# A change to a kernel

A Trainium2 kernel in raw Bass. Each change is traced through the code before it is run; then its result is given, and at the end why.

## The inputs

From the reference program:

~~~python
kernel_name = 'mk_gnn_preln_d4_gnn_r32_d9e126'
~~~

The reference program's inputs, by name, type and shape:

~~~text
x: float32 [3125, 16]
src: int32 [100000]
dst: int32 [100000]
edge_attr_16: float32 [100000, 16]
edge_type_8: int32 [100000]
edge_weight: float32 [100000]
L0_gnn_edge_emb: float32 [8, 256]
L0_gnn_w_ih: float32 [48, 16]
L0_gnn_w_hh: float32 [48, 16]
L0_gnn_b_ih: float32 [48]
L0_gnn_b_hh: float32 [48]
L1_gnn_W_msg: float32 [16, 256]
L1_gnn_b_msg: float32 [256]
L1_gnn_W_attn: float32 [16, 256]
L1_gnn_b_attn: float32 [256]
L2_gnn_w0: float32 [16, 128]
L2_gnn_b0: float32 [128]
L2_gnn_w1: float32 [128, 128]
L2_gnn_b1: float32 [128]
L2_gnn_w2: float32 [128, 128]
L2_gnn_b2: float32 [128]
L2_gnn_w3: float32 [128, 16]
L2_gnn_b3: float32 [16]
L3_gnn_W1: float32 [64, 32]
L3_gnn_b1: float32 [64]
L3_gnn_W2: float32 [16, 64]
L3_gnn_b2: float32 [16]
~~~

## The kernel

This version passes the check below. Parts that the changes do not touch are left out, as marked.

~~~python
from contextlib import ExitStack
import concourse.bass as bass
from concourse import mybir
ALU = mybir.AluOpType
ACT = mybir.ActivationFunctionType
AX = mybir.AxisListType
F32 = mybir.dt.float32
I32 = mybir.dt.int32
BF16 = mybir.dt.bfloat16
FP16 = mybir.dt.float16
P = 128
N, E, D = 3125, 100000, 16
NB = -(-N // P)
NP = NB * P
TAIL = N - (NB - 1) * P
EP, EC = P, 784
MAIN, REST = E // P, E % P
NX = NB + 1
NS = 8
SC = EC // NS
TB = 8
NT = -(-2 * ((E + NB * (2 * P - 1)) // (2 * P)) // (2 * TB)) * 2 * TB
SLOTS = NT * P
IT = NT // (2 * TB)
ONE, FIELDS, REC = 16, 17, 24
WGT, SRC, TIX, LO, SRCC, KEY, LOE, NF = range(8)
# ... lines 27 to 31 left out
KP = len(PARTS) * K17
BT = 8
# ... lines 34 to 39 left out
AHEAD = 4
class Net:
    pass
def makers(nc, ctx, stage):
    def sb(name, shape, dt=F32):
        return ctx.enter_context(nc.sbuf_tensor(f"{stage}_{name}", shape, dt))
    def ps(name, shape, dt=F32):
        return ctx.enter_context(nc.psum_tensor(f"{stage}_{name}", shape, dt))
    def sem(name):
        made = nc.alloc_semaphore(f"{stage}_{name}")
        ctx.callback(PAST.append, made)
        return made
    return sb, ps, sem
# ... lines 53 to 60 left out
        sb, ps, sem = makers(nc, ctx, "rec")
        dst_i, src_i, typ_i, tmp_i = (sb(n, [EP, EC], I32) for n in ("dst_i", "src_i", "typ_i", "tmp_i"))
# ... lines 63 to 76 left out
        block = ctx.enter_context(nc.Block())
# ... lines 78 to 179 left out
        sb, ps, sem = makers(nc, ctx, "hist")
        hot_lo = sb("hot_lo", [EP, 2, NS // 2, P, 2], BF16)
        hot_hi = sb("hot_hi", [EP, 2, NS // 2, NX, 2], BF16)
# ... lines 183 to 189 left out
        counted, step, mm = sem("counted"), sem("step"), sem("mm")
        block = ctx.enter_context(nc.Block())
# ... lines 192 to 261 left out
        sb, ps, sem = makers(nc, ctx, "rank")
        pair = lambda n: [sem(n + "0"), sem(n + "1")]
        key_row, hi_row = sb("key_row", [EP, 2, NS, EP]), sb("hi_row", [NX, 2, NS, EP])
        hot_lo = sb("hot_lo", [EP, 2, NS // 2, P, 2], BF16)
        hot_hi = sb("hot_hi", [EP, 2, NS // 2, NX, 2], BF16)
# ... lines 267 to 274 left out
        hots, looked, counted = pair("hots"), pair("looked"), pair("counted")
        state, at_row, rec_in, sent = pair("state"), pair("at_row"), pair("rec_in"), pair("sent")
        chain, seeded, loads = sem("chain"), sem("seeded"), sem("loads")
# ... lines 278 to 281 left out
        block = ctx.enter_context(nc.Block())
        @block.sync
        def _(sp):
            with sp.Fori(0, turns) as i:
                for h in range(2):
                    sp.wait_ge(row_used[h], i + 1)
                    sp.dma_start(key_row[:, h], key_rows[bass.ds(2 * i + h, 1)].to_broadcast([EP, NS, EP])).then_inc(row_in[h], 16)
                    sp.dma_start(hi_row[:, h], hi_rows[bass.ds(2 * i + h, 1)].to_broadcast([NX, NS, EP])).then_inc(row_in[h], 16)
# ... lines 290 to 385 left out
        sb, ps, sem = makers(nc, ctx, "wts")
        zeroed, loaded, marks, step, all_in, spread = sem("zeroed"), sem("loaded"), sem("marks"), sem("step"), sem("all_in"), sem("spread")
        w_all, w_part = sb("w_all", [K17, 512]), sb("w_part", [K17, 3, 512], BF16)
        chan, row_i, row_f = sb("chan", [3 * D, 256]), sb("row_i", [3 * D, 1], I32), sb("row_f", [3 * D, 1])
        block = ctx.enter_context(nc.Block())
# ... lines 391 to 410 left out
        def _(pool):
            pool.iota(chan[:, :], pattern=[[1, D], [0, D]], base=0, channel_multiplier=0,
                      allow_small_or_imprecise_dtypes=True).then_inc(marks, 1)
            pool.iota(row_i[:, :], pattern=[[0, 1]], base=0, channel_multiplier=1).then_inc(marks, 1)
# ... lines 415 to 454 left out
        sb, ps, sem = makers(nc, ctx, "bt")
        iota, past = sb("iota", [NB, NT2]), sb("past", [NB, 2, NT2], BF16)
# ... lines 457 to 460 left out
        iota_s, mark_s, past_s, used, step, saved, row_in, ended = map(sem, names)
        block = ctx.enter_context(nc.Block())
        @block.gpsimd
        def _(pool):
            pool.iota(iota[:, :], pattern=[[1, NT2]], base=0, channel_multiplier=0,
                      allow_small_or_imprecise_dtypes=True).then_inc(iota_s, 1)
        @block.sync
        def _(sp):
            with nc.allow_non_contiguous_dma(reason="the ends of 625 buckets, turned"):
                sp.dma_start(m.ends_dram.rearrange("(s b) -> b s", b=NB), m.ends[:, :]).then_inc(saved, 16)
            sp.wait_ge(saved, 16)
            sp.dma_start(row[:, :], m.ends_dram[None, :]).then_inc(row_in, 16)
# ... lines 473 to 511 left out
    total = NT2 // BT
    with ExitStack() as ctx:
        sb, ps, sem = makers(nc, ctx, "adj")
        rec, fld = sb("rec", [P, NT2, 2]), sb("fld", [P, 5, NT2], BF16)
        rest = sb("rest", [P, NT2])
        iota, zeros = sb("iota", [P, P, 2], BF16), sb("zeros", [P, 512])
        now = sb("now", [P, 2, 5, BT], BF16)
        hot, near = sb("hot", [P, 2, BT // 2, P, 2], BF16), sb("near", [P, 2, BT // 2, P, 2], BF16)
        heavy = sb("heavy", [P, 2, 3, BT // 2, P, 2], BF16)
        whole = sb("whole", [P, GROUPS, 512])
        sums = ps("sums", [P, 8 * 512])
        names = ("rec_in", "step", "now_s", "near_s", "hot_s", "done", "evac", "copied", "cleared", "ready")
        rec_in, step, now_s, near_s, hot_s, done, evac, copied, cleared, ready = map(sem, names)
        saved = [sem(f"saved{k}") for k in range(GROUPS)]
        block = ctx.enter_context(nc.Block())
# ... lines 527 to 558 left out
            def spread(h, k):
                return now[:, h, k, :].rearrange("q (a t) -> q a t", t=2)[:, :, None, :].to_broadcast(wide)
# ... lines 561 to 573 left out
        def _(pool):
            with pool.Fori(0, total) as n:
                count = pool.value_load(m.table[0:1, bass.ds(n, 1), BT:BT + 1].rearrange("o n t -> o (n t)"), min_val=1, max_val=8 * NB)
                pool.wait_ge(evac, count)
                pool.sem_inc(ready, 1)
# ... lines 579 to 616 left out
        sb, ps, sem = makers(nc, ctx, stage)
        mean, var, sq, eps = sb("mean", [P, NB]), sb("var", [P, NB]), sb("sq", [P, NB, D]), sb("eps", [P, 1])
        step, var_s, root_s = sem("step"), sem("var_s"), sem("root_s")
        block = ctx.enter_context(nc.Block())
        wide = [P, NB, D]
# ... lines 622 to 640 left out
        def _(act):
            act.wait_ge(var_s, 2)
            nc.scalar.activation(var[:, :], var[:, :], ACT.Sqrt, bias=eps[:, 0:1], scale=1.0 / D).then_inc(root_s, 1)
def type_table(nc, m):
    with ExitStack() as ctx:
        sb, ps, sem = makers(nc, ctx, "typ")
        turned = ps("turned", [D, NP])
        turned_s, rows_s, one = sem("turned_s"), sem("rows_s"), sem("one")
        block = ctx.enter_context(nc.Block())
        @block.tensor
        def _(pe):
            for b in range(NB):
                last = nc.tensor.transpose(turned[:, b * P:(b + 1) * P], m.h[:, b, :], m.ident[:, :])
            last.then_inc(turned_s, 1)
        @block.scalar
        def _(act):
            act.wait_ge(one, 1)
            act.wait_ge(turned_s, 1)
            nc.scalar.copy(m.ht[0:D, :], turned[:, :]).then_inc(rows_s, 1)
        @block.vector
        def _(dve):
            nc.vector.memset(m.ht[:, :], 1.0).then_inc(one, 1)
    with ExitStack() as ctx:
        sb, ps, sem = makers(nc, ctx, "tab")
        table, prod = ps("table", [P, NP]), sb("prod", [P, NP])
        made, out_s, saved = sem("made"), sem("out_s"), sem("saved")
        block = ctx.enter_context(nc.Block())
        @block.tensor
        def _(pe):
            for b in range(NB):
                last = nc.tensor.matmul(table[:, b * P:(b + 1) * P], m.ht[0:D, b * P:(b + 1) * P], m.emb[:, :], start=True,
                                        stop=True, skip_group_check=True)
            last.then_inc(made, 1)
        @block.scalar
        def _(act):
            act.wait_ge(made, 1)
            nc.scalar.copy(prod[:, :], table[:, :]).then_inc(out_s, 1)
        @block.sync
        def _(sp):
            sp.wait_ge(out_s, 1)
            sp.dma_start(m.typed.rearrange("(b q t) d -> q b (t d)", q=P, t=8),
                         prod[:, :].rearrange("q (b c) -> q b c", b=NB)).then_inc(saved, 16)
            sp.wait_ge(saved, 16)
# ... lines 684 to 686 left out
    _, values = nc.values_load_multi_w_load_instructions(m.pair[0:1, bass.ds(pair, n)], engines=[engine], min_val=0, max_val=NB - 1,
                                                         skip_runtime_bounds_check_because=COUNTED)
# ... lines 689 to 693 left out
        last = nc.tensor.matmul(ap[:, c:c + w], m.zero_row[0:1, 0:rows], m.zero_row[0:1, 0:w], start=True, stop=True,
                                skip_group_check=True)
    return last
def middle(nc, m):
    part, groups, DEEP = NT // 8, NT // TB, 24
    turns, wide = NT // 32, 32 * NB
    with ExitStack() as ctx:
        sb, ps, sem = makers(nc, ctx, "mid")
        idx, ring = sb("idx", [P, NT], I32), sb("ring", [P, DEEP, TB, 2 * D])
        rec, split3 = sb("rec", [P, 2, TB, REC]), sb("split3", [P, 2, TB, KP], BF16)
        rest, out = sb("rest", [P, TB, K17]), sb("out", [KP, 2, TB * P], BF16)
        hot_d, hot_s = sb("hot_d", [P, 2, TB, P]), sb("hot_s", [P, 2, TB // 2, P, 2], BF16)
        iota = sb("iota", [P, P, 2], BF16)
        src_i, hi_i, lo_i = (sb(n, [P, NT], I32) for n in ("src_i", "hi_i", "lo_i"))
        real, hi, hot, lo = sb("real", [P, NT]), sb("hi", [P, NT]), sb("hot", [P, NT, NB], BF16), sb("lo", [P, NT], BF16)
# ... lines 709 to 711 left out
        row_n, run, first, off = (sb(n, [NB, NB]) for n in ("row_n", "run", "first", "off"))
# ... lines 713 to 717 left out
        tally, small, shared, sums = ps("tally", [part, 512]), ps("small", [NB, 512]), ps("shared", [P, 512]), ps("sums", [P, 512])
# ... lines 719 to 729 left out
        gathered = [sem(f"gathered{k}") for k in range(4)]
        with ExitStack() as phase:
            load_sb, _, _ = makers(nc, phase, "midl")
            parts = load_sb("parts", [P, 2, part // 2, REC])
# ... lines 734 to 738 left out
        block = ctx.enter_context(nc.Block())
# ... lines 740 to 742 left out
        slot = m.fields
# ... lines 744 to 822 left out
            def link(ins):
                c[0] = c[0] + 1
                ins.then_inc(chain, 1)
                dve.wait_ge(chain, c[0])
# ... lines 827 to 1005 left out
        sb, ps, sem = makers(nc, ctx, "gru")
# ... lines 1007 to 1009 left out
        block = ctx.enter_context(nc.Block())
        @block.tensor
        def _(pe):
            for b in range(NB):
                last = nc.tensor.transpose(turned[:, b * P:(b + 1) * P], m.sums[:, b, 0:D], m.ident[:, :])
            last.then_inc(turned_s, 1)
        @block.vector
        def _(dve):
            nc.vector.memset(mt[:, :], 1.0).then_inc(one, 1)
            dve.wait_ge(one, 1)
            dve.wait_ge(turned_s, 1)
            nc.vector.tensor_copy(mt[0:D, :], turned[:, :]).then_inc(one, 1)
    with ExitStack() as ctx:
        sb, ps, sem = makers(nc, ctx, "gat")
# ... lines 1024 to 1026 left out
        made, act_s, step = sem("made"), sem("act_s"), sem("step")
        block = ctx.enter_context(nc.Block())
# ... lines 1029 to 1069 left out
HB = 4
W40 = D + 3 * D // 2
HT = NT // HB
class Turn:
    def __init__(self, i, p, period):
        self.i, self.p, self.period = i, p, period
        self.n = i * period + p
    def mod(self, k):
        return self.p % k
    def div(self, k):
        return self.i * (self.period // k) + self.p // k
    def plus(self, d):
        return Turn(self.i, self.p + d, self.period)
# ... lines 1083 to 1100 left out
def inside(n, total=HT):
    return not isinstance(n, int) or 0 <= n < total
def wait(eng, sem, value):
    if not isinstance(value, int) or value > 0:
        eng.wait_ge(sem, value)
# ... lines 1106 to 1108 left out
def gather(pool, table, idx, ring, idx_s, gathered, freed, tiles, turns):
# ... lines 1110 to 1117 left out
def attention_rows(nc, m):
    with ExitStack() as ctx:
        sb, ps, sem = makers(nc, ctx, "ar")
        row, rest = sb("row", [P, NB, W40]), sb("rest", [P, NB, D])
        step, saved = sem("step"), sem("saved")
        parts = row[:, :, :].bitcast(BF16)[:, :, 2 * D:2 * W40]
        block = ctx.enter_context(nc.Block())
        @block.vector
        def _(dve):
            nc.vector.tensor_copy(row[:, :, 0:D], m.h[:, :, :])
            split(nc, dve, step, m.h[:, :, :], rest[:, :, :], [parts[:, :, k * D:(k + 1) * D] for k in range(3)])
        @block.sync
        def _(sp):
            sp.wait_ge(step, 4)
            sp.dma_start(m.node40.rearrange("(b q) d -> q b d", q=P), row[:, :, :]).then_inc(saved, 16)
            sp.wait_ge(saved, 16)
# ... lines 1134 to 1141 left out
def segment_max(nc, m):
    with ExitStack() as ctx:
        sb, ps, sem = makers(nc, ctx, "mx")
        idx, ring = sb("idx", [P, NT], I32), sb("ring", [P, AHEAD, HB, W40])
        src_t, src_w = sb("src_t", [3 * D, 2, 512], BF16), sb("src_w", [P, 2, 512])
        feat, far, hot = sb("feat", [KP, 2, 512], BF16), sb("far", [P, 2, 512]), sb("hot", [P, 2, HB, P])
        logit, run, run_e = sb("logit", [P, 2, 512]), sb("run", [P, 2, 2, 512]), sb("run_e", [P, 2, HB, 256])
        src_ps, wide, net = ps("src_ps", [3 * D, 512], BF16), ps("wide", [P, 2, 512]), ps("net", [P, 2, 512])
        back, best = [ps("back0", [P, 2, 256]), ps("back1", [P, 2, 256])], ps("best", [P, 2, 256])
        gathered, loaded = [sem(f"gathered{k}") for k in range(AHEAD)], [sem("loaded0"), sem("loaded1")]
# ... lines 1152 to 1155 left out
        block = ctx.enter_context(nc.Block())
# ... lines 1157 to 1168 left out
        def _(pool):
            gather(pool, m.node40, idx, ring, idx_s, gathered, held, HB, HT)
        @block.vector
        def _(dve):
# ... lines 1173 to 1179 left out
            def turn(q, h):
# ... lines 1181 to 1200 left out
        def _(act):
            def sources(r):
                act.wait_ge(src_s, r.n + 1)
                nc.scalar.copy(src_t[:, r.mod(2)], src_ps[:, :]).then_inc(src_t_s, 1)
                nc.scalar.copy(m.held[:, bass.ds(r.n * HB, HB), :], ring[:, r.mod(AHEAD), :, 0:D]).then_inc(held, 1)
# ... lines 1206 to 1209 left out
            def turn(r):
# ... lines 1211 to 1221 left out
        def _(pe):
            def sources(r):
                slot = r.mod(AHEAD)
# ... lines 1225 to 1242 left out
            def turn(r):
# ... lines 1244 to 1269 left out
        sb, ps, sem = makers(nc, ctx, "spt")
        step = sem("step")
        block = ctx.enter_context(nc.Block())
# ... lines 1273 to 1281 left out
def soft_sums(nc, m):
    turns, sets = NT // 2, 3
    period, last_ones = 12, (NT // 2) % 12
    with ExitStack() as ctx:
        sb, ps, sem = makers(nc, ctx, "sm")
        feat, low = sb("feat", [KP, 2, 512], BF16), sb("low", [P, 2, 512], FP16)
        hot_t, hot = sb("hot_t", [P, 2, 512], BF16), sb("hot", [P, 2, HB, P])
        both = sb("both", [P, 2, 2, 2, 256])
# ... lines 1290 to 1292 left out
        sums = [ps(f"sums{k}", [P, 512]) for k in range(2)]
# ... lines 1294 to 1298 left out
        block = ctx.enter_context(nc.Block())
# ... lines 1300 to 1317 left out
        def _(pool):
            pool.wait_ge(order_in, 32)
            for t in range(NT):
                pool.indirect_dma_start(m.slots2, bass.IndirectOffsetOnAxis(ap=row2[:, t:t + 1], axis=0),
                                        rec2[:, t, :], None).then_inc(m.ordered, 16)
        @block.vector
        def _(dve):
# ... lines 1325 to 1332 left out
            def enter(r):
                k = r.mod(sets)
                wide = [P, 2, 2 * D, D]
# ... lines 1336 to 1345 left out
            def add(r):
# ... lines 1347 to 1350 left out
                wait(dve, kept, r.n)
                nc.vector.tensor_tensor(row, row, sums[r.mod(2)][:, :], ALU.add).then_inc(kept, 1)
            def turn(r):
# ... lines 1354 to 1373 left out
        def _(act):
            def turn(r):
                act.wait_ge(tops_s, r.n + 1)
                wait(act, sums_s, r.n - 1)
                nc.scalar.activation(both[:, r.mod(2), :, 0, :], net_a[r.mod(sets)][:, :, :], ACT.Exp).then_inc(exp_s, 1)
            rounds(act, turns, period, last_ones, turn)
        @block.tensor
        def _(pe):
            values = []
            def network(r):
                k, h = r.mod(sets), r.mod(4) // 2
                if r.mod(2) == 0:
                    pe.wait_ge(loaded[h], (r.div(4) + 1) * 32)
                wait(pe, both_s, r.n - sets + 1)
# ... lines 1388 to 1393 left out
            def top(r, b):
                k, h = r.mod(sets), r.mod(4) // 2
                if r.mod(2) == 0:
                    pe.wait_ge(hot_t_s, r.div(2) + 1)
# ... lines 1398 to 1405 left out
            def spread(r):
                h = r.mod(4) // 2
                if r.mod(2) == 0:
                    pe.wait_ge(hot_s, r.div(2) + 1)
                pe.wait_ge(both_s, r.n + 1)
                wait(pe, kept, r.n - 1)
# ... lines 1412 to 1415 left out
            def turn(r):
# ... lines 1417 to 1425 left out
            first = blocks_of(nc, m, mybir.EngineType.PE, 0, 2)
# ... lines 1427 to 1433 left out
def attend(nc, m):
    with ExitStack() as ctx:
        sb, ps, sem = makers(nc, ctx, "att")
        half = NB // 2 + 1
        none, total = sb("none", [P, half, 256]), sb("total", [P, NB, D])
        step = sem("step")
        block = ctx.enter_context(nc.Block())
        @block.gpsimd
        def _(pool):
            pool.wait_ge(m.ordered, 16 * NT)
        @block.vector
        def _(dve):
            c = [0]
            def link(ins):
                c[0] = c[0] + 1
                ins.then_inc(step, 1)
                dve.wait_ge(step, c[0])
            for b in (slice(0, half), slice(half, NB)):
                den, num = m.acc[:, b, 0:256], m.acc[:, b, 256:512]
                now = none[:, 0:b.stop - b.start, :]
# ... lines 1454 to 1458 left out
            nc.vector.tensor_tensor(m.x[:, :, :], m.x[:, :, :], total[:, :, :], ALU.add).then_inc(step, 1)
def convolve(nc, m, stage, layer, width):
    with ExitStack() as ctx:
        sb, ps, sem = makers(nc, ctx, stage)
        sums = ps("sums", [width, NP])
        made, done = sem("made"), sem("done")
        block = ctx.enter_context(nc.Block())
        @block.sync
        def _(sp):
            for s in range(RING, NB):
                load_strip(nc, m, sp, NB * layer + s)
        @block.vector
        def _(dve):
            dve.wait_ge(made, 1)
            nc.vector.tensor_tensor(m.agg[0:width, :], sums[:, :], m.dinv_row[0:width, :], ALU.mult).then_inc(done, 1)
        @block.tensor
        def _(pe):
            for b in range(NB):
                nc.tensor.matmul(sums[:, b * P:(b + 1) * P], m.g[:, b, 0:width], m.twice[:, :], start=b % 4 == 0, stop=False,
                                 skip_group_check=True)
# ... lines 1479 to 1488 left out
def dense(nc, m, stage, k):
    with ExitStack() as ctx:
        sb, ps, sem = makers(nc, ctx, stage)
        out = ps("out", [P, NP])
        made, done = sem("made"), sem("done")
        block = ctx.enter_context(nc.Block())
        @block.tensor
        def _(pe):
            for c in range(0, NP, 512):
                w = min(512, NP - c)
                last = nc.tensor.matmul(out[:, c:c + w], m.conv_w[k][:, :], m.agg[0:D, c:c + w], start=True, stop=True)
            last.then_inc(made, 1)
        @block.scalar
        def _(act):
            act.wait_ge(made, 1)
            nc.scalar.activation(m.hidden[:, :], out[:, :], ACT.Relu, bias=m.conv_b[k][:, 0:1]).then_inc(done, 1)
def project(nc, m, stage, k, width, activate):
    with ExitStack() as ctx:
        sb, ps, sem = makers(nc, ctx, stage)
        out = ps("out", [P, NB, width])
        made, scaled, ready = sem("made"), sem("scaled"), sem("ready")
        block = ctx.enter_context(nc.Block())
        @block.scalar
        def _(act):
            if activate:
                nc.scalar.activation(m.hidden[:, :], m.agg[:, :], ACT.Relu, bias=m.conv_b[k - 1][:, 0:1]).then_inc(ready, 1)
        @block.tensor
        def _(pe):
            if activate:
                pe.wait_ge(ready, 1)
            for b in range(NB):
                last = nc.tensor.matmul(out[:, b, :], m.hidden[:, b * P:(b + 1) * P], m.conv_w[k][:, :], start=True, stop=True,
                                        skip_group_check=True)
            last.then_inc(made, 1)
        @block.vector
        def _(dve):
            dve.wait_ge(made, 1)
            nc.vector.tensor_tensor(m.g[:, :, 0:width], out[:, :, :], m.dinv[:, :, None].to_broadcast([P, NB, width]),
                                    ALU.mult).then_inc(scaled, 1)
        @block.sync
        def _(sp):
            for s in range(RING):
                load_strip(nc, m, sp, NB * k + s)
def close_convolutions(nc, m):
    with ExitStack() as ctx:
        sb, ps, sem = makers(nc, ctx, "clo")
        out = ps("out", [P, 512])
        ready, made, done = sem("ready"), sem("made"), sem("done")
        block = ctx.enter_context(nc.Block())
        @block.scalar
        def _(act):
            nc.scalar.activation(m.hidden[0:D, :], m.agg[0:D, :], ACT.Identity, bias=m.conv_b[3][:, 0:1]).then_inc(ready, 1)
        @block.tensor
        def _(pe):
            pe.wait_ge(ready, 1)
            for b in range(NB):
                last = nc.tensor.transpose(out[:, b * D:(b + 1) * D], m.hidden[0:D, b * P:(b + 1) * P], m.ident[0:D, 0:D])
            last.then_inc(made, 1)
        @block.vector
        def _(dve):
            dve.wait_ge(made, 1)
            nc.vector.tensor_tensor(m.x[:, :, :], m.x[:, :, :], out[:, 0:NB * D].rearrange("q (b d) -> q b d", d=D),
                                    ALU.add).then_inc(done, 1)
def node_factors(nc, m):
    with ExitStack() as ctx:
        sb, ps, sem = makers(nc, ctx, "nf")
        saved, loaded, scaled = sem("saved"), sem("loaded"), sem("scaled")
        block = ctx.enter_context(nc.Block())
        @block.vector
        def _(dve):
            nc.vector.tensor_scalar(m.twice[:, :], m.ident[:, :], 2.0, None, ALU.mult).then_inc(scaled, 1)
            nc.vector.tensor_tensor(m.g[:, :, 0:D], m.h[:, :, :], m.dinv[:, :, None].to_broadcast([P, NB, D]), ALU.mult).then_inc(scaled, 1)
# ... lines 1561 to 1570 left out
HW = D + 4
def sheaf_rows(nc, m):
    with ExitStack() as ctx:
        sb, ps, sem = makers(nc, ctx, "shr")
        wide, rest = sb("wide", [P, NB, HW]), sb("rest", [P, NB, HW])
        filled, step, saved = sem("filled"), sem("step"), sem("saved")
        block = ctx.enter_context(nc.Block())
        @block.vector
        def _(dve):
            nc.vector.memset(wide[:, :, :], 0.0).then_inc(filled, 1)
            dve.wait_ge(filled, 1)
            nc.vector.tensor_copy(wide[:, :, 0:D], m.h[:, :, :]).then_inc(filled, 1)
            nc.vector.tensor_copy(wide[:, :, D], m.dis[:, :]).then_inc(filled, 1)
            dve.wait_ge(filled, 3)
            split(nc, dve, step, wide[:, :, :], rest[:, :, :], [m.wide3[:, :, k, :] for k in range(3)])
        @block.sync
        def _(sp):
            sp.wait_ge(filled, 3)
            sp.dma_start(m.node20.rearrange("(b q) d -> q b d", q=P), wide[:, :, :]).then_inc(saved, 16)
            sp.wait_ge(saved, 16)
def sheaf_messages(nc, m):
    total = NT // TB
# ... lines 1593 to 1617 stand in the diff
            def load(q, h):
                n = 2 * q + h
                wait(sp, hot_t_s, n - 1)
                sp.dma_start(low[:, h], low_rows[bass.ds(n, 1)].to_broadcast([P, TB * P])).then_inc(loaded[h], 16)
            batches(sp, total, 3, 1, load)
        @block.vector
        def _(dve):
            def far_hots(r):
                n, q, h = r.n, r.div(2), r.mod(2)
# ... lines 1627 to 1647 stand in the diff
                def link(ins):
                    c[0] = c[0] + 1
                    ins.then_inc(chain, 1)
# ... lines 1651 to 1666 stand in the diff
                    link(nc.vector.tensor_reduce(dot[:, :, :], sq[:, :, :, :], AX.X, ALU.add))
                    link(nc.vector.scalar_tensor_tensor(msg[:, :, :, :].rearrange("q t a d -> q (t a) d"),
# ... lines 1669 to 1700 stand in the diff
                act.wait_ge(et_s, n + 1)
                nc.scalar.copy(ends_t[:, :], et_ps[:, :]).then_inc(ends_t_s, 1)
                for half in range(2):
# ... lines 1704 to 1727 stand in the diff
                        for part in range(3):
                            last = nc.tensor.matmul(xd[:, j, :], hot_t[:, j * P:(j + 1) * P],
                                                    m.wide3[:, bass.ds(b, 1), part, :].rearrange("q o c -> q (o c)"), start=part == 0,
# ... lines 1731 to 1736 stand in the diff
                    last = nc.tensor.transpose(et_ps[:, j * P:(j + 1) * P], ends[:, h, j, :, :].rearrange("q a d -> q (a d)"), m.ident[:, :])
                last.then_inc(et_s, 1)
            def network(n):
                pe.wait_ge(ends_t_s, n + 1)
                for c in range(0, TB * P, 512):
                    nc.tensor.matmul(hid_ps[:, c:c + 512], m.mlp1[:, :], ends_t[:, c:c + 512], start=True, stop=True).then_inc(hp_s, 1)
# ... lines 1743 to 1765 stand in the diff
                    turned_ends(n + 1, 1 - h)
                if inside(n - 1, total):
                    spread(n - 1, 1 - h)
                if inside(n + 1, total):
                    network(n + 1)
                if inside(n + 2, total):
                    far_ends(q + 1, h)
# ... lines 1773 to 1778 stand in the diff
            far_ends(0, 1)
# ... lines 1780 to 1836 stand in the diff
        done, saved = sem("done"), sem("saved")
        block = ctx.enter_context(nc.Block())
        @block.vector
        def _(dve):
            nc.vector.scalar_tensor_tensor(m.x[:, :, :].rearrange("q b d -> q (b d)"), m.h[:, :, :].rearrange("q b d -> q (b d)"), 0.0,
                                           m.x[:, :, :].rearrange("q b d -> q (b d)"), ALU.max, ALU.add).then_inc(done, 1)
        @block.sync
        def _(sp):
            sp.wait_ge(done, 1)
            sp.dma_start(out[0:(NB - 1) * P, :].rearrange("(b q) d -> q b d", q=P), m.x[:, 0:NB - 1, :]).then_inc(saved, 16)
            sp.dma_start(out[(NB - 1) * P:N, :], m.x[0:TAIL, NB - 1, :]).then_inc(saved, 16)
            sp.wait_ge(saved, 32)
# ... lines 1849 to 1852 left out
def build(nc, a, out):
    PAST.clear()
# ... lines 1855 to 1863 left out
    m.typed, m.node20 = dram("typed", [NP * 8, D]), dram("node20", [NP, HW])
    m.slots2, m.base2, m.ends_dram = dram("slots2", [SLOTS2 + SLOTS, 2]), dram("base2", [NT * NB]), dram("ends_dram", [NB * NB])
    m.near, m.rec2_dram = dram("near", [NB, P, ROW]), dram("rec2_dram", [P, NT, 2])
    m.row2_dram = nc.dram_tensor("row2_dram", [P, NT], I32).ap()
    m.dinv_dram = dram("dinv_dram", [NP])
    with ExitStack() as ctx:
        def on(scope):
            return lambda name, shape, dt=F32: scope.enter_context(nc.sbuf_tensor(name, shape, dt))
        sb = on(ctx)
        m.pool_passed, m.pe_passed = ctx.enter_context(nc.semaphore("pool_passed")), ctx.enter_context(nc.semaphore("pe_passed"))
        m.ordered = ctx.enter_context(nc.semaphore("ordered"))
        m.fields = sb("fields", [P, NT, NF])
        m.ident_bf, m.widen, m.w6 = sb("ident_bf", [P, P], BF16), sb("widen", [3 * D, 256], BF16), sb("w6", [KP, 512], BF16)
        m.ident, m.below, m.above = (sb(n, [P, P]) for n in ("ident", "below", "above"))
        m.iota_row, m.iota_col = sb("iota_row", [P, P]), sb("iota_col", [P, 1])
        m.zero_row = sb("zero_row", [1, 512])
        m.pair = sb("pair", [1, NT // 2], I32)
        m.ends = sb("ends", [NB, NB])
# ... lines 1882 to 1888 left out
        m.mlp1, m.mlp_b1, m.mlp2, m.mlp_b2 = sb("mlp1", [2 * D, P]), sb("mlp_b1", [P, 1]), sb("mlp2", [P, 2 * D]), sb("mlp_b2", [P, 2 * D])
        early = ExitStack()
        m.blk_hot = on(early)("blk_hot", [NB, NT])
        with ExitStack() as scope:
            rb = on(scope)
# ... lines 1894 to 1902 left out
        with ExitStack() as scope:
            rb = on(scope)
# ... lines 1905 to 1912 left out
        with ExitStack() as scope:
            rb = on(scope)
            m.rec2, m.row2 = rb("rec2", [P, NT, 2]), rb("row2", [P, NT], I32)
            m.top3, m.held = rb("top3", [P, NB, 3, 256], BF16), rb("held", [P, NT, D])
            normalise(nc, m, "n1")
            attention_rows(nc, m)
            with ExitStack() as tops:
# ... lines 1920 to 1922 left out
            m.acc = rb("acc", [P, NB, 512])
# ... lines 1924 to 1926 left out
        with ExitStack() as scope:
            rb = on(scope)
            m.table, m.marks = rb("table", [1, NT2 // BT, BT + 1], I32), rb("marks", [1, NB, 8], I32)
            bucket_table(nc, m)
            adjacency(nc, m)
        with ExitStack() as scope:
            rb = on(scope)
            m.strips, m.twice = rb("strips", [P, RING, NP]), rb("twice", [P, P])
            m.strip_in = [scope.enter_context(nc.semaphore(f"strip_in{k}")) for k in range(RING)]
            m.strip_used = scope.enter_context(nc.semaphore("strip_used"))
            m.g, m.agg, m.hidden, m.dinv_row = rb("g", [P, NB, P]), rb("agg", [P, NP]), rb("hidden", [P, NP]), rb("dinv_row", [P, NP])
# ... lines 1938 to 1942 left out
            convolve(nc, m, "c1", 1, P)
            project(nc, m, "p2", 2, P, True)
            convolve(nc, m, "c2", 2, P)
            project(nc, m, "p3", 3, D, True)
            convolve(nc, m, "c3", 3, D)
# ... lines 1948 to 1958 stand in the diff
    import concourse.bacc as _bacc
    from concourse import mybir as _mybir
    from concourse.bass_utils import run_bass_kernel_spmd as _run
    nc = _bacc.Bacc("TRN2", target_bir_lowering=False, num_devices=1)
    arrays, aps = {}, {}
# ... lines 1964 to 1971 left out
~~~

## The check

Each version is built for the chip and then run in the instruction-level simulator with its race detector on. The run must end, and the outputs must be finite and agree with the reference within bounds. A version can fail by a data race, a semaphore race, a deadlock, NaN or inf, wrong values, a read of memory that it has not written, or a refusal by the build. The simulator fills memory that was never written with NaN and refuses most reads of bytes that still belong to an earlier tile.

## Change 1, to the kernel above

~~~diff
--- before.py
+++ after.py
@@ -1593,25 +1593,37 @@
     with ExitStack() as ctx:
         sb, ps, sem = makers(nc, ctx, "sh")
         idx, ring, low = sb("idx", [P, NT], I32), sb("ring", [P, AHEAD, TB, HW]), sb("low", [P, 2, TB * P], FP16)
-        hot, hot_t = sb("hot", [P, 2, TB // 2, P, 2], BF16), sb("hot_t", [P, TB * P], BF16)
-        lows, iota = sb("lows", [P, NT], BF16), sb("iota", [P, P, 2], BF16)
+        hi_i, lo_i, hi, real = sb("hi_i", [P, NT], I32), sb("lo_i", [P, NT], I32), sb("hi", [P, NT]), sb("real", [P, NT])
+        lows, iota = sb("lows", [P, total, 2 * TB], BF16), sb("iota", [P, P, 2], BF16)
+        hot_16, hot = sb("hot_16", [P, 2, TB, P, 2], BF16), sb("hot", [P, 2, TB, P, 2])
+        hot_t, outer = sb("hot_t", [P, TB * P], BF16), sb("outer", [P, 2, TB, NB * D])
         ends, ends_t, hid = sb("ends", [P, 2, TB, 2, D]), sb("ends_t", [2 * D, TB * P]), sb("hid", [P, TB * P])
         vec, sq, swap = sb("vec", [P, TB, 2, D]), sb("sq", [P, TB, 2, D]), sb("swap", [P, TB, 2, D])
         norm, dot, coef, msg = sb("norm", [P, TB, 2]), sb("dot", [P, TB, 2]), sb("coef", [P, 2, TB]), sb("msg", [P, TB, 2, D])
-        rest, three, both = sb("rest", [P, TB, D]), sb("three", [P, 2, TB, 3 * D], BF16), sb("both", [P, 2, TB, 2, D])
-        xd, et_ps, hid_ps = ps("xd", [P, TB, HW]), ps("et_ps", [2 * D, TB * P]), ps("hid_ps", [P, TB * P])
-        v_ps, sums = ps("v_ps", [P, TB, 2 * D]), ps("sums", [P, 512])
+        both = sb("both", [P, 2, TB, 2, D])
+        shared, et_ps, hid_ps = ps("shared", [P, 512]), ps("et_ps", [2 * D, TB * P]), ps("hid_ps", [P, TB * P])
+        v_ps, sums, far_sums = ps("v_ps", [P, TB, 2 * D]), ps("sums", [P, 512]), ps("far_sums", [P, 512])
+        xd = shared[:, 0:TB * HW].rearrange("q (t c) -> q t c", c=HW)
+        hot_hi = shared[:, 256:256 + TB * NB].rearrange("q (t s) -> q t s", s=NB)
         gathered, loaded = [sem(f"gathered{k}") for k in range(AHEAD)], [sem("loaded0"), sem("loaded1")]
-        names = ("idx_s", "hot_t_s", "hot_s", "xd_s", "ends_s", "et_s", "ends_t_s", "hp_s", "hid_s", "v_s", "vec_s", "norm_s",
-                 "root_s", "three_s", "kept_s", "used", "chain")
-        (idx_s, hot_t_s, hot_s, xd_s, ends_s, et_s, ends_t_s, hp_s, hid_s, v_s, vec_s, norm_s, root_s, three_s,
-         kept_s, used, chain) = map(sem, names)
-        block = ctx.enter_context(nc.Block())
-        LINKS = 17
+        names = ("idx_s", "step", "hot_t_s", "hot_s", "cast_s", "xd_s", "ends_s", "near_s", "coef_s", "et_s", "ends_t_s", "hp_s", "hid_s",
+                 "v_s", "bias_s", "sq_s", "norm_s", "root_s", "swap_s", "both_s", "hi_s", "outer_s", "used", "far_used", "chain")
+        (idx_s, step, hot_t_s, hot_s, cast_s, xd_s, ends_s, near_s, coef_s, et_s, ends_t_s, hp_s, hid_s,
+         v_s, bias_s, sq_s, norm_s, root_s, swap_s, both_s, hi_s, outer_s, used, far_used, chain) = map(sem, names)
+        block = ctx.enter_context(nc.Block())
+        LINKS = 10
         shape = [P, TB, 2, D]
         @block.gpsimd
         def _(pool):
-            gather(pool, m.node20, idx, ring, idx_s, gathered, ends_s, TB, total)
+            pool.wait_ge(idx_s, 1)
+            for n in range(total):
+                if n >= AHEAD:
+                    pool.wait_ge(coef_s, n - AHEAD + 1)
+                    pool.wait_ge(near_s, n - AHEAD + 1)
+                for j in range(TB):
+                    t = n * TB + j
+                    pool.indirect_dma_start(ring[:, n % AHEAD, j, :], None, m.node20,
+                                            bass.IndirectOffsetOnAxis(ap=idx[:, t:t + 1], axis=0)).then_inc(gathered[n % AHEAD], 16)
         @block.sync
         def _(sp):
             low_rows = m.low_row.rearrange("(c n) -> c n", n=TB * P)
@@ -1627,21 +1639,32 @@
                 dve.wait_ge(loaded[h], (q + 1) * 16)
                 wait(dve, xd_s, n)
                 nc.vector.tensor_scalar(hot_t[:, :], low[:, h], m.iota_col[:, 0:1], None, ALU.is_equal).then_inc(hot_t_s, 1)
-            def spread_hots(n, h):
-                wait(dve, used, n - 1)
-                wide = [P, TB // 2, P, 2]
-                now = lows[:, bass.ds(n * TB, TB)].rearrange("q (a t) -> q a t", t=2)
-                nc.vector.tensor_tensor(hot[:, h], now[:, :, None, :].to_broadcast(wide), iota[:, None, :, :].to_broadcast(wide),
+            def hots(r):
+                n, h = r.n, r.mod(2)
+                wait(dve, cast_s, n - 1)
+                wide = [P, TB, P, 2]
+                now = lows[:, bass.ds(n, 1), :].rearrange("q o (a t) -> q (o a) t", t=2)
+                nc.vector.tensor_tensor(hot_16[:, h], now[:, :, None, :].to_broadcast(wide), iota[:, None, :, :].to_broadcast(wide),
                                         ALU.is_equal).then_inc(hot_s, 1)
             def gather_ends(r):
                 n, h, slot = r.n, r.mod(2), r.mod(AHEAD)
+                dve.wait_ge(xd_s, n + 1)
+                nc.vector.tensor_copy(ends[:, h, :, 1, :], xd[:, :, 0:D]).then_inc(ends_s, 1)
                 dve.wait_ge(gathered[slot], (r.div(AHEAD) + 1) * 16 * TB)
-                dve.wait_ge(xd_s, n + 1)
-                nc.vector.tensor_copy(ends[:, h, :, 0, :], ring[:, slot, :, 0:D])
-                nc.vector.tensor_copy(coef[:, h, :], ring[:, slot, :, D])
-                nc.vector.tensor_copy(ends[:, h, :, 1, :], xd[:, :, 0:D]).then_inc(ends_s, 1)
-                dve.wait_ge(ends_s, n + 1)
-                nc.vector.tensor_tensor(coef[:, h, :], xd[:, :, D], coef[:, h, :], ALU.mult).then_inc(vec_s, 1)
+                wait(dve, both_s, n - 1)
+                nc.vector.tensor_tensor(coef[:, h, :], xd[:, :, D], ring[:, slot, :, D], ALU.mult).then_inc(coef_s, 1)
+            def spread_far(r):
+                n, h = r.n, r.mod(2)
+                now = bass.ds(n * TB, TB)
+                wait(dve, outer_s, n)
+                nc.vector.tensor_tensor(hot_hi, hi[:, now][:, :, None].to_broadcast([P, TB, NB]),
+                                        m.iota_row[:, None, 1:NB + 1].to_broadcast([P, TB, NB]), ALU.is_equal).then_inc(hi_s, 1)
+                wait(dve, far_used, n - 1)
+                dve.wait_ge(both_s, n + 1)
+                dve.wait_ge(hi_s, n + 1)
+                nc.vector.tensor_tensor(outer[:, h].rearrange("q t (s d) -> q t s d", d=D),
+                                        both[:, h, :, 0, :][:, :, None, :].to_broadcast([P, TB, NB, D]),
+                                        hot_hi[:, :, :, None].to_broadcast([P, TB, NB, D]), ALU.mult).then_inc(outer_s, 1)
             def turn(r):
                 n, h = r.n, r.mod(2)
                 c = [LINKS * n]
@@ -1651,16 +1674,19 @@
                     dve.wait_ge(chain, c[0])
                 def flat(t):
                     return t[:, :, :, :].rearrange("q t a d -> q t (a d)")
-                spread_hots(n, h)
+                hots(r)
                 dve.wait_ge(v_s, 2 * n + 2)
-                link(nc.vector.tensor_tensor(flat(vec), v_ps[:, :, :], m.mlp_b2[:, None, :].to_broadcast([P, TB, 2 * D]), ALU.add))
-                link(nc.vector.tensor_tensor(sq[:, :, :, :], vec[:, :, :, :], vec[:, :, :, :], ALU.mult))
-                nc.vector.tensor_reduce(norm[:, :, :], sq[:, :, :, :], AX.X, ALU.add).then_inc(norm_s, 1)
+                nc.vector.tensor_tensor(flat(vec), v_ps[:, :, :], m.mlp_b2[:, None, :].to_broadcast([P, TB, 2 * D]), ALU.add).then_inc(bias_s, 1)
                 if inside(n + 2, total):
                     far_hots(r.plus(2))
+                dve.wait_ge(sq_s, n + 1)
+                nc.vector.tensor_reduce(norm[:, :, :], sq[:, :, :, :], AX.X, ALU.add).then_inc(norm_s, 1)
+                if inside(n - 1, total):
+                    spread_far(r.plus(-1))
                 dve.wait_ge(root_s, n + 1)
                 link(nc.vector.tensor_scalar(norm[:, :, :], norm[:, :, :], 1e-12, None, ALU.max))
                 link(nc.vector.reciprocal(norm[:, :, :], norm[:, :, :]))
+                dve.wait_ge(bias_s, n + 1)
                 link(nc.vector.tensor_tensor(vec[:, :, :, :], vec[:, :, :, :], norm[:, :, :, None].to_broadcast(shape), ALU.mult))
                 def reflect(y):
                     link(nc.vector.tensor_tensor(sq[:, :, :, :], vec[:, :, :, :], y, ALU.mult))
@@ -1669,32 +1695,40 @@
                                                         vec[:, :, :, :].rearrange("q t a d -> q (t a) d"), 2.0,
                                                         dot[:, :, :].rearrange("q t a -> q (t a)")[:, :, None].to_broadcast([P, 2 * TB, D]),
                                                         ALU.mult, ALU.mult))
+                dve.wait_ge(near_s, n + 1)
                 reflect(ends[:, h])
-                nc.vector.tensor_tensor(swap[:, :, 1, :], ends[:, h, :, 0, :], msg[:, :, 0, :], ALU.subtract)
-                link(nc.vector.tensor_tensor(swap[:, :, 0, :], ends[:, h, :, 1, :], msg[:, :, 1, :], ALU.subtract))
+                nc.vector.tensor_tensor(swap[:, :, 1, :], ends[:, h, :, 0, :], msg[:, :, 0, :], ALU.subtract).then_inc(swap_s, 1)
+                nc.vector.tensor_tensor(swap[:, :, 0, :], ends[:, h, :, 1, :], msg[:, :, 1, :], ALU.subtract).then_inc(swap_s, 1)
+                dve.wait_ge(swap_s, 2 * n + 2)
                 reflect(swap[:, :, :, :])
                 link(nc.vector.tensor_tensor(msg[:, :, :, :], swap[:, :, :, :], msg[:, :, :, :], ALU.subtract))
-                wait(dve, kept_s, n - 1)
-                link(nc.vector.tensor_tensor(both[:, h, :, :, :].rearrange("q t a d -> q t (a d)"), flat(msg),
-                                             coef[:, h, :, None].to_broadcast([P, TB, 2 * D]), ALU.mult))
                 wait(dve, used, n - 1)
-                near = both[:, h, :, 1, :]
-                link(nc.vector.tensor_copy(three[:, h, :, 0:D], near))
-                link(nc.vector.tensor_tensor(rest[:, :, :], near, three[:, h, :, 0:D], ALU.subtract))
-                link(nc.vector.tensor_copy(three[:, h, :, D:2 * D], rest[:, :, :]))
-                nc.vector.tensor_tensor(three[:, h, :, 2 * D:3 * D], rest[:, :, :], three[:, h, :, D:2 * D],
-                                        ALU.subtract).then_inc(three_s, 1)
+                nc.vector.tensor_tensor(both[:, h, :, :, :].rearrange("q t a d -> q t (a d)"), flat(msg),
+                                        coef[:, h, :, None].to_broadcast([P, TB, 2 * D]), ALU.mult).then_inc(both_s, 1)
                 if inside(n + 2, total):
                     gather_ends(r.plus(2))
             nc.vector.tensor_copy(idx[:, :], m.fields[:, :, SRC]).then_inc(idx_s, 1)
-            nc.vector.tensor_copy(lows[:, :], m.fields[:, :, LO])
-            nc.vector.tensor_copy(iota[:, :, :], m.iota_row[:, :, None].to_broadcast([P, P, 2]))
+            dve.wait_ge(idx_s, 1)
+            nc.vector.tensor_single_scalar(hi_i[:, :], idx[:, :], 7, ALU.logical_shift_right).then_inc(step, 1)
+            nc.vector.tensor_single_scalar(lo_i[:, :], idx[:, :], P - 1, ALU.bitwise_and).then_inc(step, 1)
+            nc.vector.tensor_scalar(real[:, :], m.fields[:, :, LO], 0.0, None, ALU.is_ge).then_inc(step, 1)
+            dve.wait_ge(step, 3)
+            nc.vector.scalar_tensor_tensor(hi[:, :], hi_i[:, :], 1.0, real[:, :], ALU.add, ALU.mult).then_inc(step, 1)
+            nc.vector.tensor_copy(lows[:, :, 0:TB], m.fields[:, :, LO].rearrange("q (n t) -> q n t", t=TB)).then_inc(step, 1)
+            nc.vector.tensor_copy(lows[:, :, TB:2 * TB], lo_i[:, :].rearrange("q (n t) -> q n t", t=TB)).then_inc(step, 1)
+            nc.vector.tensor_copy(iota[:, :, :], m.iota_row[:, :, None].to_broadcast([P, P, 2])).then_inc(step, 1)
+            dve.wait_ge(step, 7)
             for k in range(2):
                 far_hots(Turn(0, k, AHEAD))
                 gather_ends(Turn(0, k, AHEAD))
             rounds(dve, total, AHEAD, AHEAD, turn)
+            spread_far(Turn((total - 1) // AHEAD, (total - 1) % AHEAD, AHEAD))
             dve.wait_ge(used, total)
-            nc.vector.tensor_tensor(m.h[:, :, :], m.h[:, :, :], sums[:, 0:NB * D].rearrange("q (b d) -> q b d", d=D), ALU.add).then_inc(norm_s, 1)
+            nc.vector.tensor_tensor(m.h[:, :, :], m.h[:, :, :], sums[:, 0:NB * D].rearrange("q (b d) -> q b d", d=D), ALU.add).then_inc(step, 1)
+            dve.wait_ge(step, 8)
+            dve.wait_ge(far_used, total)
+            nc.vector.tensor_tensor(m.h[:, :, :], m.h[:, :, :], far_sums[:, 0:NB * D].rearrange("q (b d) -> q b d", d=D),
+                                    ALU.add).then_inc(step, 1)
         @block.scalar
         def _(act):
             def network(n):
@@ -1704,24 +1738,39 @@
                     act.wait_ge(hp_s, 2 * n + half + 1)
                     nc.scalar.activation(hid[:, half * 512:(half + 1) * 512], hid_ps[:, half * 512:(half + 1) * 512], ACT.Relu,
                                          bias=m.mlp_b1[:, 0:1]).then_inc(hid_s, 1)
-            def turn(q, h):
-                n = 2 * q + h
+            def near_ends(r):
+                n, h, slot = r.n, r.mod(2), r.mod(AHEAD)
+                act.wait_ge(gathered[slot], (r.div(AHEAD) + 1) * 16 * TB)
+                nc.scalar.copy(ends[:, h, :, 0, :], ring[:, slot, :, 0:D]).then_inc(near_s, 1)
+            def turn(r):
+                n, h = r.n, r.mod(2)
+                act.wait_ge(bias_s, n + 1)
+                nc.scalar.activation(sq[:, :, :, :], vec[:, :, :, :], ACT.Square).then_inc(sq_s, 1)
                 act.wait_ge(norm_s, n + 1)
                 nc.scalar.activation(norm[:, :, :], norm[:, :, :], ACT.Sqrt).then_inc(root_s, 1)
                 if inside(n + 1, total):
                     network(n + 1)
-                act.wait_ge(three_s, n + 1)
-                nc.scalar.copy(m.parts[:, bass.ds(n * TB, TB), :], both[:, h, :, 0, :]).then_inc(kept_s, 1)
+                act.wait_ge(hot_s, n + 1)
+                wait(act, used, n - 1)
+                wait(act, far_used, n - 1)
+                nc.scalar.copy(hot[:, h], hot_16[:, h]).then_inc(cast_s, 1)
+                if inside(n + 2, total):
+                    act.wait_ge(swap_s, 2 * n + 2)
+                    near_ends(r.plus(2))
+            for k in range(2):
+                near_ends(Turn(0, k, AHEAD))
             network(0)
-            batches(act, total, 1, 1, turn)
+            rounds(act, total, AHEAD, AHEAD, turn)
         @block.tensor
         def _(pe):
             clear(nc, m, sums[:, :])
+            clear(nc, m, far_sums[:, :])
             def far_ends(q, h):
                 n = 2 * q + h
                 blocks = blocks_of(nc, m, mybir.EngineType.PE, n * (TB // 2), TB // 2)
                 pe.wait_ge(hot_t_s, n + 1)
-                wait(pe, vec_s, n)
+                wait(pe, ends_s, n)
+                wait(pe, coef_s, n)
                 for k in range(TB // 2):
                     b = blocks[k]
                     for j in (2 * k, 2 * k + 1):
@@ -1731,6 +1780,7 @@
                                                     stop=part == 2, skip_group_check=True)
                 last.then_inc(xd_s, 1)
             def turned_ends(n, h):
+                pe.wait_ge(near_s, n + 1)
                 pe.wait_ge(ends_s, n + 1)
                 pe.sem_inc(m.pe_passed, 1)
                 for j in range(TB):
@@ -1743,23 +1793,28 @@
             def vectors(n, half):
                 pe.wait_ge(hid_s, 2 * n + half + 1)
                 if half == 0:
-                    wait(pe, norm_s, n)
+                    wait(pe, bias_s, n)
                 for j in range(half * TB // 2, (half + 1) * TB // 2):
                     last = nc.tensor.matmul(v_ps[:, j, :], hid[:, j * P:(j + 1) * P], m.mlp2[:, :], start=True, stop=True,
                                             skip_group_check=True)
                 last.then_inc(v_s, 1)
             def spread(n, h):
                 blocks = blocks_of(nc, m, mybir.EngineType.PE, n * (TB // 2), TB // 2)
-                pe.wait_ge(hot_s, n + 1)
-                pe.wait_ge(three_s, n + 1)
+                pe.wait_ge(cast_s, n + 1)
+                pe.wait_ge(both_s, n + 1)
                 for k in range(TB // 2):
                     b = blocks[k]
                     for j in (2 * k, 2 * k + 1):
-                        for part in range(3):
-                            last = nc.tensor.matmul(sums[:, bass.ds(b * D, D)], hot[:, h, k, :, j % 2],
-                                                    three[:, h, j, part * D:(part + 1) * D], start=False, stop=True,
-                                                    skip_group_check=True)
+                        last = nc.tensor.matmul(sums[:, bass.ds(b * D, D)], hot[:, h, k, :, j % 2], both[:, h, j, 1, :], start=False,
+                                                stop=True, skip_group_check=True)
                 last.then_inc(used, 1)
+            def sources(n, h, first, end):
+                pe.wait_ge(outer_s, n + 1)
+                for j in range(first, end):
+                    last = nc.tensor.matmul(far_sums[:, 0:NB * D], hot[:, h, TB // 2 + j // 2, :, j % 2], outer[:, h, j, :], start=False,
+                                            stop=True, skip_group_check=True)
+                if end == TB:
+                    last.then_inc(far_used, 1)
             def turn(q, h):
                 n = 2 * q + h
                 if inside(n + 1, total):
@@ -1773,6 +1828,8 @@
                 if inside(n + 1, total):
                     for half in range(2):
                         vectors(n + 1, half)
+                if inside(n - 1, total):
+                    sources(n - 1, 1 - h, 0, TB)
             far_ends(0, 0)
             turned_ends(0, 0)
             network(0)
@@ -1780,57 +1837,9 @@
             for half in range(2):
                 vectors(0, half)
             batches(pe, total, 1, 3, turn)
-            spread(total - 1, (total - 1) % 2)
-def to_sources(nc, m):
-    total = NT // TB
-    with ExitStack() as ctx:
-        sb, ps, sem = makers(nc, ctx, "srl")
-        src_i, hi_i, lo_i = (sb(n, [P, NT], I32) for n in ("src_i", "hi_i", "lo_i"))
-        hi, lo, real = sb("hi", [P, NT]), sb("lo", [P, NT]), sb("real", [P, NT])
-        hot_lo, hot_hi = sb("hot_lo", [P, 2, TB, P]), sb("hot_hi", [P, TB, NB])
-        outer = sb("outer", [P, 2, TB, NB * D])
-        sums = ps("sums", [P, 512])
-        step, hi_s, outer_s, used = sem("step"), sem("hi_s"), sem("outer_s"), sem("used")
-        block = ctx.enter_context(nc.Block())
-        @block.vector
-        def _(dve):
-            nc.vector.tensor_scalar(real[:, :], m.fields[:, :, LO], 0.0, None, ALU.is_ge)
-            nc.vector.tensor_copy(src_i[:, :], m.fields[:, :, SRC]).then_inc(step, 1)
-            dve.wait_ge(step, 1)
-            nc.vector.tensor_single_scalar(hi_i[:, :], src_i[:, :], 7, ALU.logical_shift_right).then_inc(step, 1)
-            nc.vector.tensor_single_scalar(lo_i[:, :], src_i[:, :], P - 1, ALU.bitwise_and).then_inc(step, 1)
-            dve.wait_ge(step, 3)
-            nc.vector.tensor_copy(lo[:, :], lo_i[:, :])
-            nc.vector.scalar_tensor_tensor(hi[:, :], hi_i[:, :], 1.0, real[:, :], ALU.add, ALU.mult).then_inc(step, 1)
-            dve.wait_ge(step, 4)
-            def turn(q, h):
-                n = 2 * q + h
-                now = bass.ds(n * TB, TB)
-                nc.vector.tensor_tensor(hot_hi[:, :, :], hi[:, now][:, :, None].to_broadcast([P, TB, NB]),
-                                        m.iota_row[:, None, 1:NB + 1].to_broadcast([P, TB, NB]), ALU.is_equal).then_inc(hi_s, 1)
-                wait(dve, used, n - 1)
-                nc.vector.tensor_tensor(hot_lo[:, h], lo[:, now][:, :, None].to_broadcast([P, TB, P]),
-                                        m.iota_row[:, None, :].to_broadcast([P, TB, P]), ALU.is_equal)
-                dve.wait_ge(hi_s, n + 1)
-                nc.vector.tensor_tensor(outer[:, h].rearrange("q t (s d) -> q t s d", d=D),
-                                        m.parts[:, now, :][:, :, None, :].to_broadcast([P, TB, NB, D]),
-                                        hot_hi[:, :, :, None].to_broadcast([P, TB, NB, D]), ALU.mult).then_inc(outer_s, 1)
-                dve.wait_ge(outer_s, n + 1)
-            batches(dve, total, 3, 1, turn)
-            dve.wait_ge(used, total)
-            nc.vector.tensor_tensor(m.h[:, :, :], m.h[:, :, :], sums[:, 0:NB * D].rearrange("q (b d) -> q b d", d=D),
-                                    ALU.add).then_inc(step, 1)
-        @block.tensor
-        def _(pe):
-            clear(nc, m, sums[:, :])
-            def turn(q, h):
-                n = 2 * q + h
-                pe.wait_ge(outer_s, n + 1)
-                for j in range(TB):
-                    last = nc.tensor.matmul(sums[:, 0:NB * D], hot_lo[:, h, j, :], outer[:, h, j, :], start=False, stop=True,
-                                            skip_group_check=True)
-                last.then_inc(used, 1)
-            batches(pe, total, 1, 1, turn)
+            last = total - 1
+            spread(last, last % 2)
+            sources(last, last % 2, 0, TB)
 def finish(nc, m, out):
     with ExitStack() as ctx:
         sb, ps, sem = makers(nc, ctx, "fin")
@@ -1948,11 +1957,10 @@
             close_convolutions(nc, m)
         with ExitStack() as scope:
             rb = on(scope)
-            m.parts, m.wide3 = rb("parts", [P, NT, D]), rb("wide3", [P, NB, 3, HW], BF16)
+            m.wide3 = rb("wide3", [P, NB, 3, HW], BF16)
             normalise(nc, m, "n3")
             sheaf_rows(nc, m)
             sheaf_messages(nc, m)
-            to_sources(nc, m)
             finish(nc, m, out)
 def kernel(**inputs):
     import numpy as _np
~~~

### Trace

1. Hunks in order.
- 1593: new SBUF `hi_i, lo_i, hi, real, hot_16, outer`, fp32 `hot`, wider `lows`; PSUM `shared` (holding `xd`, `hot_hi`) and `far_sums`; new semaphores; `LINKS = 10`; inline gather waiting on `coef_s`, `near_s`.
- 1627: `hots` writes `hot_16`; `gather_ends` loses the near copy; new `spread_far`.
- 1651: `bias_s`, `sq_s` replace two links.
- 1669: `swap_s`, `both_s`; `three` removed; new prologue and tail.
- 1704: ScalarE gains Square, the cast to `hot`, `near_ends`.
- 1731, 1743, 1773: TensorE waits; fp32 `spread`; new `sources`.
- 1780, 1948: `to_sources` and `m.parts` removed.

2. Numbers. NB = 25. (100000 + 25·255)//256 = 415, doubled 830, rounded up to a multiple of 16: NT = 832, total = 104. HW = 20.

3. PSUM space. `shared` 1 bank, `et_ps` 2, `hid_ps` 2, `v_ps` (256 fp32) at most 1, `sums` 1, `far_sums` 1: 8 of 8. `xd` takes columns 0–159, `hot_hi` 256–455, both under 512.

4. SBUF per partition, bytes: idx 3328, ring 2560, low 4096, four [P, NT] tensors 13312, lows 3328, iota 512, hot_16 8192, hot 16384, hot_t 2048, outer 25600, ends 2048, ends_t 4096, hid 4096, vec/sq/swap/msg 4096, both 2048, small ones about 200: about 96 KB. `m.fields` adds 23296, and `m.parts` (53248) is gone. Lines 1882–1888 are left out; the printed sum is far below 208 KiB.

5. Links. max, reciprocal, mult (3), first reflect (3), second reflect (3), subtract (1): 10, equal to `LINKS`. `step` counts 3 + 4 = 7, then 8, matching both waits.

6. Layout. Row n of `lows` holds 8 destination lows, then 8 source lows; as pairs, a = 0..3 are destinations and a = 4..7 sources. `spread` reads `hot[:, h, k, :, j % 2]` with k = 0..3, `sources` reads `TB // 2 + j // 2` = 4..7. Padding slots have `hi` = 0, which matches none of 1..25, so their `outer` rows are zero. `hot_hi` is an fp32 VectorE write to PSUM, and each VectorE op has at most one PSUM input.

7. Bank `shared`: can a TensorE write of `xd` overlap VectorE use of `hot_hi`? The Trainium skill, "PSUM — Partial Sum Buffer", states that different columns of one bank and quadrant still collide. `far_ends(n+2)` starts after `hot_t_s >= n+3`, raised by `far_hots(r.plus(2))` in VectorE turn n. `spread_far(r.plus(-1))` follows in that same turn, after only `sq_s` and, inside it, `outer_s`, `far_used`, `both_s`, `hi_s`. It has no wait on `xd_s`.
On TensorE, turn n runs `turned_ends(n+1)`, `spread(n-1)`, `network(n+1)`, then `far_ends(q + 1, h)` = far_ends(n+2). Its waits are `hot_t_s`, `ends_s >= n+2`, `coef_s >= n+2`; the last two come from VectorE turn n−1. No wait on `outer_s` precedes it: `sources(n-1)` comes later in the turn.
Turn 1 by hand: VectorE raises `hot_t_s` to 4, then writes `hot_hi` for batch 0 and reads it for `outer` (3200 elements per partition). TensorE needs `cast_s >= 1`, `both_s >= 1`, `ends_t_s >= 3`... corrected: `network(2)` needs `ends_t_s >= 3`, which ScalarE raises in its turn 1 after the Sqrt, which waits on `norm_s >= 2`. `norm_s` is raised just before `spread_far(0)`. So `far_ends(3)` starts shortly after that reduce, while VectorE is in `spread_far(0)` on the same bank. Nothing orders the 24 matmuls against the two VectorE ops, and the same holds for n = 1..101. This is an unordered TensorE write against a VectorE write and read of one bank on all four quadrants.

8. Does the accumulation state of that bank suffer? VectorE writes leave the written-bits alone and `start=part == 0` clears bits, not data, so `hot_hi` values survive.

9. `ends[:, h, :, 1, :]`. `gather_ends(n+2)` writes it after `xd_s >= n+3` only. Its last earlier VectorE reader is the second `swap` subtract, waited on by `swap_s >= 2n+2` earlier in the turn. The TensorE transposes of batch n precede `far_ends(n+2)`, and matmuls complete in program order by the Trainium skill, "TensorE: Matmul & The Clock Gate". Closed by `xd_s`.

10. `ends[:, h, :, 0, :]` on ScalarE. `near_ends(n+2)` waits `swap_s >= 2n+2`; the transposes of batch n were waited on in `network(n)` through `et_s`. Readers wait `near_s >= n+1` on both engines.

11. `coef`. Written in `gather_ends(m)` after `wait(dve, both_s, m - 1)`, the op that read `coef` of batch m−2. Is the read in turn n ordered after the write? No direct `coef_s` wait stands on VectorE, but TensorE `far_ends(n+1)` waits `coef_s >= n+1`, and VectorE waited `xd_s >= n+2` in `gather_ends(n+1)`. For n = 103 there is no `far_ends(104)`; TensorE's last `coef_s` wait is 103 and GpSimd's is 100, while the write raises it to 104. The read has many linked ops between, and the old code likewise had no direct wait, so this remains a possible report late in the run, behind step 7.

12. `sq`, `vec`. Square in ScalarE turn n waits `bias_s >= n+1`; the bias add follows the links of turn n−1 that used `sq` and `vec`. The reduce waits `sq_s`. The first reflect overwrites `sq` after `root_s`, which follows `norm_s`. `v_ps` reuse waits `bias_s >= n`.

13. `hot`, `hot_16`, `outer`, `both`. `hots(n)` waits `cast_s >= n-1`; the cast waits `used` and `far_used >= n-1`; `outer[:, h]` waits `far_used >= n-1`; `hot_hi` waits `outer_s >= n`. `both[:, h]` in turn n waits `used >= n-1`; its other reader, `spread_far(n-2)`, is covered by `outer_s >= n-1` in `spread_far(n-1)` of the same turn.

14. Deadlock? ScalarE turn n needs `far_used >= n-1`, from `sources(n-2)` at the end of TensorE turn n−1. That needs `outer_s >= n-1` from VectorE turn n−1 and `vectors(n)`, fed by ScalarE turn n−1. All depend on earlier turns. In the prologue `turned_ends(0)` needs `near_s >= 1`, which needs only the gather. The ring slot of batch 4 is freed at `coef_s >= 1`, `near_s >= 1`. At the tail `spread_far(103)` gives `outer_s` = 104, then `used` and `far_used` reach 104. No cycle appears.

15. Weighing. Space, shapes, counts and values hold by the printed lines. The unordered pair of step 7 exists from turn 1 onward, over about a hundred turns, and the timing makes real overlap likely; the bytes are disjoint, so it shows only as a bank conflict. The `coef` read of step 11 comes last. The forecast is a data race on bank `shared`, between `far_ends(n+2)` and `spread_far(n-1)`.

Verdict before the run: it fails with a data race (chance of passing: 22 in 100).

### Result

The version failed with a data race.

~~~text
PsumBankConflict: PSUM bank conflict (core 0): PE WRITE(sh_shared) and the earlier DVE READ(sh_shared) both use PSUM bank 0, partitions 0-31, and nothing orders them: the earlier instruction is DVE instruction #7149 and engine PE is only synchronized with DVE instructions through #7147.
Prior Instruction I-27564 : DVE TensorTensor wait:S[sh_hi_s]>=1 out=[dt.float32@sh_outer_set:[[6400, 128], [1, 3200]]] in=[dt.float32@sh_both_set:[[512, 128], [32, 8], [0, 25], [1, 16]], dt.float32@sh_shared_set+256:[[512, 128], [1, 200], [0, 16]]] op=AluOpType.mult  update:S[sh_outer_s]++1
Current Instruction I-29016 :  PE Matmult out=[dt.float32@sh_shared_set:[[512, 128], [1, 20]]] in=[dt.bfloat16@wide3_set:R[PE_tmp_29014][[1500, 128], [1, 20]], dt.bfloat16@sh_hot_t_set:[[1024, 128], [1, 128]]] start_tensor_calc=True stop_tensor_calc=False tile_size=(128, 128) tile_position=(0, 0) 
~~~

## Trying a fix

Step 7 found it: I-27564 is the `outer` product of `spread_far(0)`, DVE #7149; I-29016 is the `xd` matmul of `far_ends(3)`, known only to follow #7147. The repair tried here makes `far_ends(n)` wait for `spread_far(n - 3)`, hence `outer_s >= n - 2`.

~~~diff
--- before.py
+++ after.py
@@ -1772,4 +1772,5 @@
                 wait(pe, ends_s, n)
                 wait(pe, coef_s, n)
+                wait(pe, outer_s, n - 2)
                 for k in range(TB // 2):
                     b = blocks[k]
~~~

`outer_s >= n - 2` puts `far_ends(n)` after both VectorE operations of `spread_far(n - 3)`; the next `spread_far` already follows `xd_s >= n + 1`. The awaited product stands in VectorE turn n - 2 and needs only earlier TensorE turns, so no cycle is seen. Increments of `outer_s` are chained by its own waits. The remaining risk is a later fault, hidden by this early stop, in the tail or the sums. Chance of passing: 82 in 100.

The patched version passed the check.

The run confirms that the missing order was the only fault the check reports; the patched version was not run on a chip. The patch cures it: `far_ends(n)` now starts after `spread_far(n - 3)` has read `hot_hi`. It keeps the shared bank and gives up any overlap of those two. Nothing showed in the tail or the sums. The forecast's claim of no cycle rested on the unprinted `rounds` and `batches`, and the run bore it out.

## Why change 1 failed

In the kernel before the change the `far_ends` matmuls wrote an `xd` with its own PSUM tensor, and `hot_hi` lay in SBUF, so the two could not share a bank.

The rule is in the message and in the Trainium skill, "PSUM — Partial Sum Buffer": two engines that access one bank and quadrant at the same time collide, even at disjoint columns. On a chip an overlap raises `PSUM_COLLISION` and corrupts reads (not run).

The trace in hindsight. Step 7 decided it, and it holds. The second doubt, the `coef` read of batch 103 in step 11, concerns lines that stand unchanged in the patched version, where the checker reported nothing; the `chain` waits on later VectorE ops likely cover it. That pass settles nothing about the chip. Step 4 rested on left-out allocations, steps 7 and 14 on the unprinted `rounds` and `batches`. The timing claims ("starts shortly after that reduce", "real overlap likely") were guesses; the message reports a missing order, not a measured overlap.

To carry over. When a change packs two tensors as column ranges of one PSUM bank on the same 32-partition quadrants, list every engine that touches either range and check that waits, direct or through other engines, order every pair of accesses by two different engines, in a loop in both directions; disjoint columns give no protection.
